# A change to a kernel

A Trainium2 kernel in Tile for eight cores. Each change is traced through the code before it is run; then its result is given, and at the end why.

## The inputs

From the reference program:

~~~python
kernel_name = 'mk_xattn_ffn_d2_seqx_r4_407cd9'
~~~

The reference program's inputs, by name, type and shape, before any split over the cores:

~~~text
x: bfloat16 [2, 1024, 256]
ctx_1024: bfloat16 [2, 77, 256]
L0_xattn_w_q: bfloat16 [256, 256]
L0_xattn_w_kv: bfloat16 [256, 32]
L0_xattn_w_concat: bfloat16 [256, 256]
L0_ffn_router_w: bfloat16 [8, 256]
L0_ffn_gate_w: bfloat16 [8, 1024, 256]
L0_ffn_up_w: bfloat16 [8, 1024, 256]
L0_ffn_down_w: bfloat16 [8, 256, 1024]
L1_xattn_Wq: bfloat16 [256, 256]
L1_xattn_bq: bfloat16 [256]
L1_xattn_Wk: bfloat16 [256, 256]
L1_xattn_bk: bfloat16 [256]
L1_xattn_Wv: bfloat16 [256, 256]
L1_xattn_bv: bfloat16 [256]
L1_ffn_gate_w: bfloat16 [8, 256]
L1_ffn_w1: bfloat16 [8, 256, 256]
L1_ffn_w2: bfloat16 [8, 256, 256]
L1_ffn_w3: bfloat16 [8, 256, 256]
L1_ffn_w1s: bfloat16 [1, 256, 256]
L1_ffn_w2s: bfloat16 [1, 256, 256]
L1_ffn_w3s: bfloat16 [1, 256, 256]
~~~

## The kernel

This version passes the check below.

~~~python
import numpy as np
import concourse.bass as bass
from concourse import mybir
F32 = mybir.dt.float32
F16 = mybir.dt.float16
BF16 = mybir.dt.bfloat16
I32 = mybir.dt.int32
ALU = mybir.AluOpType
AF = mybir.ActivationFunctionType
AX = mybir.AxisListType
ENG = mybir.EngineType
GROUP = [list(range(8))]
J, JP = 77, 80
PAY = 272
def input_shard_spec():
    all8 = ("core_a", "core_b", "hbm")
    return {
        "x": ("core_a", ("core_b", "hbm"), None),
        "ctx_1024": ("core_a", None, None),
        "L0_ffn_gate_w": (all8, None, None),
        "L0_ffn_up_w": (all8, None, None),
        "L0_ffn_down_w": (all8, None, None),
    }
def const_table():
    p = np.arange(128)
    t = np.zeros((128, 434), np.float16)
    t[:, :128] = np.eye(128)
    t[:, 128:136] = 0.25 * (p[:, None] // 16 == np.arange(8)[None, :])
    row = 128 * np.arange(5)[None, :] + p[:, None]
    m = (row[:, :, None] // JP == np.arange(8)[None, None, :]) & (row[:, :, None] % JP < J)
    t[:, 136:176] = m.reshape(128, 40)
    t[:, 176:304] = p[:, None] < p[None, :]
    t[:, 304:432] = p[None, :]
    t[:, 432] = p
    t[:, 433] = p + 128
    return t
def bc(ap, axis, n):
    shape = list(ap.shape)
    shape.insert(axis, n)
    return ap.unsqueeze(axis).broadcast_to(shape)
def kernel(tc, ins, outs):
    nc = tc.nc
    V, S, T, G = nc.vector, nc.scalar, nc.tensor, nc.gpsimd
    out = outs[0]
    from contextlib import ExitStack
    with ExitStack() as es:
        pool = es.enter_context(tc.sbuf_pool(name="main", bufs=1))
        wk = es.enter_context(tc.sbuf_pool(name="work", bufs=2))
        def sb(name, shape, dt):
            return pool.tile(shape, dt, name=name)
        x_sb = sb("x_sb", [128, 2, 256], BF16)
        nc.sync.dma_start(out=x_sb[:], in_=ins["x"][0].rearrange("(t p) d -> p t d", p=128))
        table = nc.inline_tensor(const_table(), name="consts")
        cst = sb("cst", [128, 434], F16)
        S.dma_start(out=cst[:], in_=table[:, :])
        sel_table = nc.inline_tensor(np.repeat(np.eye(16, dtype=np.float16)[:, :, None], 128, axis=2).reshape(16, 2048), name="sel_consts")
        sel16 = sb("sel16", [128, 16, 128], F16)
        G.memset(sel16[:], 0.0)
        ctx = sb("ctx", [J, 256], BF16)
        nc.sync.dma_start(out=ctx[:], in_=ins["ctx_1024"][0])
        wkv = sb("wkv", [128, 2, 32], BF16)
        S.dma_start(out=wkv[:], in_=ins["L0_xattn_w_kv"].rearrange("(k p) n -> p k n", p=128))
        def load_sq(name, eng):
            t = sb(name, [128, 2, 256], BF16)
            eng.dma_start(out=t[:], in_=ins[name].rearrange("(k p) n -> p k n", p=128))
            return t
        wq = load_sq("L0_xattn_w_q", nc.sync)
        wc = load_sq("L0_xattn_w_concat", nc.sync)
        rw = sb("rw", [16, 256], BF16)
        nc.sync.dma_start(out=rw[0:8, :], in_=ins["L0_ffn_router_w"][:, :])
        nc.sync.dma_start(out=rw[8:16, :], in_=ins["L1_ffn_gate_w"][:, :])
        gw = sb("gw", [128, 8, 256], BF16)
        uw = sb("uw", [128, 8, 256], BF16)
        dw = sb("dw", [128, 2, 1024], BF16)
        nc.sync.dma_start(out=gw[:], in_=ins["L0_ffn_gate_w"][0].rearrange("(c p) d -> p c d", p=128))
        nc.sync.dma_start(out=uw[:], in_=ins["L0_ffn_up_w"][0].rearrange("(c p) d -> p c d", p=128))
        nc.sync.dma_start(out=dw[:], in_=ins["L0_ffn_down_w"][0].rearrange("(c p) d -> p c d", p=128))
        wq1 = load_sq("L1_xattn_Wq", nc.sync)
        wk1 = load_sq("L1_xattn_Wk", nc.sync)
        wv1 = load_sq("L1_xattn_Wv", nc.sync)
        bkv = sb("bkv", [1, 512], BF16)
        nc.sync.dma_start(out=bkv[:, 0:256], in_=ins["L1_xattn_bk"][:].unsqueeze(0))
        nc.sync.dma_start(out=bkv[:, 256:512], in_=ins["L1_xattn_bv"][:].unsqueeze(0))
        bq = sb("bq", [128, 2], BF16)
        nc.sync.dma_start(out=bq[:], in_=ins["L1_xattn_bq"][:].rearrange("(k p) -> p k", p=128))
        nc.sync.dma_start(out=sel16[0:16].rearrange("p k t -> p (k t)"), in_=sel_table[:, :])
        w1 = sb("w1", [128, 9, 2, 256], BF16)
        w3 = sb("w3", [128, 9, 2, 256], BF16)
        w2 = sb("w2", [128, 9, 2, 256], BF16)
        for t, r, s in ((w1, "L1_ffn_w1", "L1_ffn_w1s"), (w3, "L1_ffn_w3", "L1_ffn_w3s"), (w2, "L1_ffn_w2", "L1_ffn_w2s")):
            nc.sync.dma_start(out=t[:, 8], in_=ins[s][0].rearrange("(k p) n -> p k n", p=128))
            nc.sync.dma_start(out=t[:, 0:8], in_=ins[r].rearrange("e (k p) n -> p e k n", p=128))
        id16 = cst[:, 0:128]
        kmask = cst[:, 128:136]
        vmask = cst[:, 136:176].rearrange("p (k h) -> p k h", k=5)
        tri = cst[:, 176:304]
        iota = cst[:, 304:432]
        wz = sb("wz", [128, 512], BF16)
        V.memset(wz[:], 0.0)
        tiny = sb("tiny", [128, 1], F32)
        V.memset(tiny[:], 0.0)
        S.activation(tiny[:], tiny[:], AF.Exp)
        mhalf = sb("mhalf", [128, 1], F32)
        G.memset(mhalf[:], -0.5)
        ctxTr = sb("ctxTr", [128, 2, 3, JP], BF16)
        G.memset(ctxTr[:, :, :, J:JP], 0.0)
        kexp = sb("kexp", [128, 8, JP], F16)
        G.memset(kexp[:, :, J:JP], 0.0)
        e_sb = [sb(f"e_sb{u}", [128, 8, JP], F16) for u in range(4)]
        for u in range(4):
            G.memset(e_sb[u][:, :, J:JP], 0.0)
        idb = sb("idb", [128, 128], BF16)
        onesq = sb("onesq", [128, 128], F16)
        onesb = sb("onesb", [1, 128], BF16)
        iotap = sb("iotap", [128, 2], F32)
        ones16 = sb("ones16", [128, 16], F32)
        incl0 = sb("incl0", [128, 1], F32)
        pid = V.partition_id()
        mine = [sb(f"mine{t}", [128, PAY], F16) for t in range(2)]
        every = [sb(f"every{t}", [128, 8, PAY], F16) for t in range(2)]
        hT = sb("hT", [128, 2, 256], F16)
        xc = sb("xc", [128, 2, 2048 + 128], F16)
        y = sb("y", [128, 18, 256], BF16)
        def bn(xin):
            st = wk.tile([128, 6], F32, name="bn_st")
            V.bn_stats(st[:], xin)
            return st
        def stats(xin, r_out, st=None):
            st = st or bn(xin)
            mv = wk.tile([128, 2], F32, name="bn_mv")
            V.bn_aggr(mv[:], st[:])
            ve = wk.tile([128, 1], F32, name="bn_ve")
            G.tensor_scalar(ve[:], mv[:, 1:2], 1e-5, None, ALU.add)
            return mv, G.tensor_tensor(r_out, ve[:], mhalf[:], ALU.pow)
        prT = sb("prT", [128, 128], F16)
        G.memset(prT[:], 0.0)
        scT = [sb(f"scT{t}", [128, 128], F16) for t in range(2)]
        for t in range(2):
            G.memset(scT[t][:], 0.0)
        gT = sb("gT", [128, 2, 1024], BF16)
        uT = sb("uT", [128, 2, 1024], BF16)
        dT = sb("dT", [128, 8, 256], BF16)
        rwT = sb("rwT", [128, 2, 16], BF16)
        x1h = [sb(f"x1h{t}", [128, 256], F16) for t in range(2)]
        x1l = [sb(f"x1l{t}", [128, 256], F16) for t in range(2)]
        G1 = sb("G1", [128, 2, J], F16)
        G1r = sb("G1r", [128, 2, J], F16)
        c1 = sb("c1", [128, J], F32)
        v1 = sb("v1", [J, 256], F16)
        with tc.psum_pool(name="psA", bufs=2) as ps, ExitStack() as late:
            early = ExitStack()
            pss = early.enter_context(tc.psum_pool(name="psS", bufs=2))
            def pt(shape, dt, tag="t"):
                return ps.tile(shape, dt, name=tag, tag=tag)
            junk = pss.tile([128, 2, 512], F32, name="sps")
            for i in range(8):
                T.matmul(junk[:, i % 2], wz[:, 0:128], wz[:], start=True, stop=True)
            V.tensor_copy(idb[:], id16)
            r0 = [sb(f"r0_{t}", [128, 1], F32) for t in range(2)]
            h0 = [wk.tile([128, 256], F16, name="h0") for t in range(2)]
            for t in range(2):
                mv, _ = stats(x_sb[:, t], r0[t][:])
                V.tensor_scalar(h0[t][:], x_sb[:, t], mv[:, 0:1], None, ALU.subtract)
            h0T = sb("h0T", [128, 2, 256], F16)
            hps = pt([128, 2, 2, 128], F16)
            for t in range(2):
                for k in range(2):
                    T.transpose(hps[:, k, t], h0[t][:, k * 128:(k + 1) * 128], id16)
            S.copy(h0T[:].rearrange("p k t -> p (k t)"), hps[:].rearrange("p k a b -> p (k a b)"))
            cps = pt([128, 2, JP], BF16)
            for k in range(2):
                T.transpose(cps[:, k, 0:J], ctx[:, k * 128:(k + 1) * 128], idb[0:J, 0:J])
            V.tensor_copy(ctxTr[:, :, :, 0:J], bc(cps[:, :, 0:J], 2, 3))
            wkr = sb("wkr", [128, 2, 8, 16], BF16)
            G.tensor_copy(wkr[:], bc(wkv[:, :, 0:16], 2, 8))
            kps = pt([128, J], F32)
            for k in range(2):
                T.matmul(kps[:], wkr[:, k].rearrange("p r d -> p (r d)"), ctxTr[:, k, 0, 0:J], start=k == 0, stop=k == 1)
            qps = pt([128, 2, 256], F32)
            for m in range(2):
                for k in range(2):
                    T.matmul(qps[:, m], wq[:, k, m * 128:(m + 1) * 128], h0T[:, k], start=k == 0, stop=k == 1)
            for i in range(2):
                T.matmul(junk[:, i], wz[:, 0:128], h0T[:].rearrange("p k t -> p (k t)"), start=True, stop=True)
            ctxw = ctxTr[:].rearrange("p k r j -> p k (r j)")
            V.tensor_tensor(kexp[:, :, 0:J], bc(kps[:], 1, 8), bc(kmask, 2, J), ALU.mult)
            qT = sb("qT", [128, 2, 256], F16)
            for m in range(2):
                S.copy(qT[:, m], qps[:, m])
            vexp = sb("vexp", [128, 5, 8, 17], F16)
            ops = [None, None]
            def scores(u):
                t, hf = u // 2, u % 2
                sps = pss.tile([128, 2, 512], F32, name="sps")
                for b in range(2):
                    T.matmul(sps[:, b, 0:4 * JP], qT[:, hf, t * 128:(t + 1) * 128], kexp[:, 4 * b:4 * b + 4].rearrange("p h j -> p (h j)"), start=True, stop=True)
                sv = sps[:, :, 0:4 * JP].rearrange("p b (h j) -> p b h j", h=4)
                nm = wk.tile([128, 8], F16, name="nm")
                V.tensor_reduce(nm[:].rearrange("p (b h) -> p b h", b=2), sv[:, :, :, 0:J], AX.X, ALU.max, negate=True)
                for b in range(2):
                    T.matmul(sv[:, b, :, 0:J], id16, bc(nm[:, 4 * b:4 * b + 4], 2, J), start=False, stop=True, skip_group_check=True)
                S.activation(e_sb[u][:].rearrange("p (b h) j -> p b h j", b=2)[:, :, :, 0:J], sv[:, :, :, 0:J], AF.Exp, scale=r0[t][:])
            def values(u):
                t, hf = u // 2, u % 2
                if hf == 0:
                    ops[t] = pt([128, 16, 17], F32, "o")
                eps = pt([128, 5, 128], F16)
                ef = e_sb[u][:].rearrange("p h j -> p (h j)")
                for k5 in range(5):
                    T.transpose(eps[:, k5], ef[:, k5 * 128:(k5 + 1) * 128], id16)
                eT = wk.tile([128, 5, 128], F16, name="eT")
                (S.copy if hf == 0 else V.tensor_copy)(eT[:], eps[:])
                for k5 in range(5):
                    T.matmul(ops[t][:, 8 * hf:8 * hf + 8].rearrange("p h d -> p (h d)"), eT[:, k5], vexp[:, k5].rearrange("p h d -> p (h d)"), start=k5 == 0, stop=k5 == 4)
            lps = [None, None]
            xps = [None, None]
            def tail(t):
                ri = wk.tile([128, 16], F32, name="ri")
                V.reciprocal(ri[:], ops[t][:, :, 16])
                o16 = wk.tile([128, 16, 16], F16, name="o16")
                V.tensor_tensor(o16[:], ops[t][:, :, 0:16], bc(ri[:], 2, 16), ALU.mult)
                otp = pt([128, 2, 128], F16)
                for k in range(2):
                    T.transpose(otp[:, k], o16[:].rearrange("p h d -> p (h d)")[:, k * 128:(k + 1) * 128], id16)
                oT = wk.tile([128, 2, 128], F16, name="oT")
                V.tensor_copy(oT[:], otp[:])
                xps[t] = pt([128, 256], F32, "o")
                T.matmul(xps[t][:], idb[:], x_sb[:, t], start=True, stop=False)
                for k in range(2):
                    T.matmul(xps[t][:], oT[:, k], wc[:, k], start=False, stop=k == 1)
                r1 = wk.tile([128, 1], F32, name="r1")
                mv, _ = stats(xps[t][:], r1[:])
                h1 = wk.tile([128, 256], F16, name="h1")
                V.tensor_scalar(h1[:], xps[t][:], mv[:, 0:1], None, ALU.subtract)
                S.mul(mine[t][:, 0:256], h1[:], r1[:])
                htp = pt([128, 2, 128], F16)
                for k in range(2):
                    T.transpose(htp[:, k], h1[:, k * 128:(k + 1) * 128], id16)
                V.tensor_copy(hT[:, :, t * 128:(t + 1) * 128], htp[:])
                lps[t] = pt([128, 8], F32)
                for k in range(2):
                    T.matmul(lps[t][:], hT[:, k, t * 128:(t + 1) * 128], rwT[:, k, 0:8], start=k == 0, stop=k == 1)
                m8 = wk.tile([128, 8], F32, name="m8")
                V.max(m8[:], lps[t][:])
                V.tensor_scalar(mine[t][:, 256:264], lps[t][:], m8[:, 1:2], None, ALU.is_ge)
                nm1 = wk.tile([128, 1], F32, name="nm1")
                V.tensor_scalar(nm1[:], m8[:, 0:1], r1[:], -1.0, ALU.mult, ALU.mult)
                last = S.activation(mine[t][:, 264:272], lps[t][:], AF.Exp, bias=nm1[:], scale=r1[:])
                if t == 1:
                    with tc.issue_after(last.ins):
                        S.activation(tiny[:], tiny[:], AF.Silu)
                x1f = wk.tile([128, 256], F32, name="x1f")
                S.copy(x1f[:], xps[t][:])
                S.copy(x1h[t][:], xps[t][:])
                G.tensor_tensor(x1l[t][:], x1f[:], x1h[t][:], ALU.subtract)
            scores(0)
            scores(1)
            vps = pt([128, 5, 16], F32)
            for k5 in range(5):
                o = (128 * k5) % JP
                for k in range(2):
                    T.matmul(vps[:, k5], ctxw[:, k, o:o + 128], wkv[:, k, 16:32], start=k == 0, stop=k == 1)
            G.tensor_copy(vexp[:, :, :, 16], vmask)
            vsb = sb("vsb", [128, 5, 16], F16)
            S.copy(vsb[:], vps[:])
            G.tensor_tensor(vexp[:, :, :, 0:16], bc(vsb[:], 2, 8), bc(vmask, 3, 16), ALU.mult)
            values(0)
            scores(2)
            values(1)
            scores(3)
            rps = pt([128, 2, 16], BF16)
            for k in range(2):
                T.transpose(rps[:, k], rw[:, k * 128:(k + 1) * 128], idb[0:16, 0:16])
            S.copy(rwT[:], rps[:])
            values(2)
            tail(0)
            values(3)
            early.close()
            psw = late.enter_context(tc.psum_pool(name="psW", bufs=3))
            tail(1)
            G.memset(onesq[:], 1.0)
            G.memset(onesb[:], 1.0)
            G.memset(ones16[:], 1.0)
            G.memset(incl0[:], 0.0)
            G.tensor_copy(iotap[:], cst[:, 432:434])
            for c in range(4):
                for k in range(2):
                    G.memset(xc[:, k, c * 544:(c + 1) * 544], 0.0)
            for src, dst in ((gw, gT), (uw, uT)):
                for k in range(2):
                    for hb in range(2):
                        wps = psw.tile([128, 4, 128], BF16, name="wps")
                        for c in range(4):
                            T.transpose(wps[:, c], src[:, 4 * hb + c, k * 128:(k + 1) * 128], idb[:])
                        S.copy(dst[:, k, hb * 512:(hb + 1) * 512], wps[:].rearrange("p c i -> p (c i)"))
            for hb in range(4):
                wps = psw.tile([128, 4, 128], BF16, name="wps")
                for c in range(2):
                    for oc in range(2):
                        T.transpose(wps[:, 2 * c + oc], dw[:, oc, (2 * hb + c) * 128:(2 * hb + c + 1) * 128], idb[:])
                S.copy(dT[:, 2 * hb:2 * hb + 2].rearrange("p c o -> p (c o)"), wps[:].rearrange("p c i -> p (c i)"))
        with tc.collective(replica_groups=GROUP, shared_outs=[every[0][:], every[1][:]], sems=2) as cc:
            for t in range(2):
                inc = cc.remote_dma_broadcast_einops(every[t][:], mine[t][:], remote_sem=cc.sems[t], repeat="R p f -> S p R f")
                cc.wait_inc(cc.sems[t], inc, acquire=[every[t][:]])
        ysend = [sb(f"ysend{t}", [128, 8, 256], BF16) for t in range(2)]
        yrecv = [sb(f"yrecv{t}", [128, 8, 256], BF16) for t in range(2)]
        wdiag = [sb(f"wd{t}", [128, 8, 128], F16) for t in range(2)]
        scat = sb("scat", [128, 2, 16, 128], BF16)
        with tc.psum_pool(name="psF", bufs=2) as ps, tc.psum_pool(name="psY", bufs=2) as psy, tc.sbuf_pool(name="ffn", bufs=3) as fp:
            junk = psy.tile([128, 512], F32, name="junk", bufs=1)
            m16 = sb("m16", [128, 16], F16)
            lp = sb("lp", [128, 16], F32)
            incl = sb("incl", [128, 17], F32)
            V.memset(incl[:, 0:1], 0.0)
            oi = sb("oi", [128, 48], I32)
            why = "prefix counts of at most 2048 tokens"
            def gather(t):
                ks = slice(8 * t, 8 * t + 8)
                V.tensor_copy(m16[:, ks].unsqueeze(2), every[t][:, :, 256:264][:, :, bass.ds(pid, 1)])
                rk = ps.tile([128, 2, 8], F32, name="rk", tag="pos", bufs=1)
                T.matmul(rk[:, 1], onesq[:], m16[:, ks], start=True, stop=True)
                T.matmul(rk[:, 0], tri, m16[:, ks], start=True, stop=True)
                V.tensor_tensor_scan(incl[:, 8 * t + 1:8 * t + 9], ones16[:, 0:8], rk[:, 1], incl[:, 8:9] if t else incl0[:], ALU.mult, ALU.add)
                V.tensor_copy(oi[:, ks], incl[:, ks])
                V.scalar_tensor_tensor(lp[:, ks], rk[:, 0], 1.0, m16[:, ks], ALU.add, ALU.mult)
                V.tensor_scalar(lp[:, ks], lp[:, ks], -1.0, None, ALU.add)
                offs = nc.values_load_multi_w_load_instructions(oi[0:1, ks], engines=[ENG.Activation], min_val=0, max_val=2048, skip_runtime_bounds_check_because=why)[1]
                for r in range(8):
                    s_k = fp.tile([128, 128], F16, name="s_k", bufs=8)
                    V.tensor_scalar(s_k[:], iota, lp[:, 8 * t + r:8 * t + r + 1], None, ALU.is_equal)
                    gk = (ps, psy)[r % 2].tile([128, 2, 128], F32, name="gk", tag=("up", "yp")[r % 2])
                    for dk in range(2):
                        T.matmul(gk[:, dk], every[t][:, r, dk * 128:(dk + 1) * 128], s_k[:], start=True, stop=True)
                    T.matmul(junk[:, 0:256], s_k[:], every[t][:, r, 0:256], start=True, stop=True)
                    S.copy(xc[:, :, bass.ds(offs[r], 128)], gk[:])
            with tc.manual_schedule(engines={ENG.PE}):
                gather(0)
                gather(1)
            V.tensor_copy(oi[:, 16:17], incl[:, 16:17])
            V.tensor_scalar(oi[:, 32:48], oi[:, 0:16], 7, None, ALU.logical_shift_right)
            def slots():
                om = sb("om", [128, 16], I32)
                V.tensor_scalar(om[:], oi[:, 0:16], 127, None, ALU.bitwise_and)
                pr = sb("pr", [128, 16], F32)
                G.tensor_copy(pr[:], om[:])
                G.tensor_tensor(pr[:], pr[:], lp[:], ALU.add)
                pr1 = sb("pr1", [128, 16], F32)
                G.tensor_scalar(pr1[:], pr[:], 1.0, None, ALU.add)
                G.tensor_tensor(pr1[:], pr1[:], m16[:], ALU.mult)
                pr16 = sb("pr16", [128, 16], F16)
                G.tensor_scalar(pr16[:], pr1[:], -1.0, None, ALU.add)
                prp = ps.tile([16, 128], F16, name="prp", tag="pos", bufs=1)
                T.transpose(prp[:], pr16[:], id16)
                S.copy(prT[0:16, :], prp[:])
            def scat_part(g, prT):
                bp = psy.tile([128, 4, 128], F32, name="bp", tag="yp")
                for i in range(4):
                    T.matmul(bp[:, i], sel16[:, 4 * g + i], prT[:], start=True, stop=True)
                bs16 = fp.tile([128, 512], F16, name="bs16")
                S.copy(bs16[:], bp[:].rearrange("p k t -> p (k t)"))
                for w in range(2):
                    V.tensor_scalar(scat[:, w, 4 * g:4 * g + 4].rearrange("p k t -> p (k t)"), bs16[:], iotap[:, w:w + 1], None, ALU.is_equal)
            def weights():
                em = sb("em", [128, 16, 8], F16)
                for t in range(2):
                    V.tensor_tensor(em[:, 8 * t:8 * t + 8], every[t][:, :, 264:272], every[t][:, :, 256:264], ALU.mult)
                dn = sb("dn", [128, 16], F32)
                V.tensor_reduce(dn[:], em[:], AX.X, ALU.add)
                V.reciprocal(dn[:], dn[:])
                wn = sb("wn", [128, 16, 8], F16)
                V.tensor_tensor(wn[:], em[:], bc(dn[:], 2, 8), ALU.mult)
                stp = ps.tile([128, 2, 128], F32, name="stp", tag="pos", bufs=1)
                for t in range(2):
                    T.matmul(stp[:, 0, 64 * t:64 * t + 64], onesq[:], every[t][:, :, 256:264], start=True, stop=True)
                T.matmul(stp[:, 1], onesq[:], wn[:].rearrange("p k e -> p (k e)"), start=True, stop=True)
                allst = sb("allst", [128, 2, 8], F32)
                V.tensor_reduce(allst[:], stp[:].rearrange("p s (k e) -> p s e k", e=8), AX.X, ALU.add)
                cnt = sb("cnt", [128, 8], F32)
                V.tensor_scalar(cnt[:], allst[:, 0], 1.0, None, ALU.max)
                V.reciprocal(cnt[:], cnt[:])
                mw = sb("mw", [128, 8], F32)
                V.tensor_tensor(mw[:], cnt[:], allst[:, 1], ALU.mult)
                for t in range(2):
                    wt = sb(f"wt{t}", [128, 8], F16)
                    G.tensor_tensor(wt[:], mine[t][:, 256:264], mw[:], ALU.mult)
                    G.tensor_tensor(wdiag[t][:], bc(id16, 1, 8), bc(wt[:], 2, 128), ALU.mult)
            def ffn(c0, n, between=None):
                h = fp.tile([128, 8, 512], BF16, name="hh", bufs=2)
                for hc in range(8):
                    gp = ps.tile([128, 512], F32, name="gp")
                    up = ps.tile([128, 512], F32, name="up")
                    for k in range(2):
                        T.matmul(gp[:, 0:n], gT[:, k, hc * 128:(hc + 1) * 128], xc[:, k, c0:c0 + n], start=k == 0, stop=k == 1)
                    for k in range(2):
                        T.matmul(up[:, 0:n], uT[:, k, hc * 128:(hc + 1) * 128], xc[:, k, c0:c0 + n], start=k == 0, stop=k == 1)
                    sg = fp.tile([128, 512], BF16, name="sg")
                    S.activation(sg[:, 0:n], gp[:, 0:n], AF.Silu)
                    V.tensor_tensor(h[:, hc, 0:n], up[:, 0:n], sg[:, 0:n], ALU.mult)
                    if between:
                        between(hc)
                for q in range((n + 255) // 256):
                    w = min(2, n // 128 - 2 * q)
                    yp = psy.tile([128, 2, 256], F32, name="yp")
                    for t in range(w):
                        for hc in range(8):
                            o = q * 256 + t * 128
                            T.matmul(yp[:, t], h[:, hc, o:o + 128], dT[:, hc], start=hc == 0, stop=hc == 7)
                    j = c0 // 128 + 2 * q
                    (S.copy if q else V.tensor_copy)(y[:, j:j + w], yp[:, 0:w])
            j0s = nc.values_load_multi_w_load_instructions(oi[0:1, 32:48], engines=[ENG.PE], min_val=0, max_val=16, skip_runtime_bounds_check_because=why)[1]
            wqT = sb("wqT", [128, 2, 256], BF16)
            k1T = sb("k1T", [128, 2, J], F16)
            def keys1():
                wps = ps.tile([128, 4, 128], BF16, name="lk", tag="pos", bufs=1)
                for ek in range(2):
                    for dk in range(2):
                        T.transpose(wps[:, 2 * ek + dk], wq1[:, dk, ek * 128:(ek + 1) * 128], idb[:])
                S.copy(wqT[:].rearrange("p k d -> p (k d)"), wps[:].rearrange("p k d -> p (k d)"))
                kp = ps.tile([128, 2, J], F32, name="lk", tag="pos", bufs=1)
                for ek in range(2):
                    for dk in range(2):
                        T.matmul(kp[:, ek], wk1[:, dk, ek * 128:(ek + 1) * 128], ctxTr[:, dk, 0, 0:J], start=dk == 0, stop=False)
                    T.matmul(kp[:, ek], bkv[:, ek * 128:(ek + 1) * 128], onesb[:, 0:J], start=False, stop=True)
                S.copy(k1T[:], kp[:])
                vp = ps.tile([J, 256], F32, name="lk", tag="pos", bufs=1)
                for dk in range(2):
                    T.matmul(vp[:], ctxTr[:, dk, 0, 0:J], wv1[:, dk], start=dk == 0, stop=False)
                T.matmul(vp[:], onesb[:, 0:J], bkv[:, 256:512], start=False, stop=True)
                S.copy(v1[:], vp[:])
            def scores1():
                gp = ps.tile([128, 2, J], F32, name="lk", tag="pos", bufs=1)
                for dk in range(2):
                    for ek in range(2):
                        T.matmul(gp[:, dk], wqT[:, ek, dk * 128:(dk + 1) * 128], k1T[:, ek], start=ek == 0, stop=ek == 1)
                S.mul(G1r[:], gp[:], 0.0625)
                cp = ps.tile([128, J], F32, name="lk", tag="pos", bufs=1)
                for ek in range(2):
                    T.matmul(cp[:], bq[:, ek:ek + 1].broadcast_to([128, 128]), k1T[:, ek], start=ek == 0, stop=ek == 1)
                S.mul(c1[:], cp[:], 0.0625)
                sp = ps.tile([128, J], F32, name="lk", tag="pos", bufs=1)
                for dk in range(2):
                    T.matmul(sp[:], onesq[:], G1r[:, dk], start=dk == 0, stop=dk == 1)
                for dk in range(2):
                    V.scalar_tensor_tensor(G1[:, dk], sp[:], -1.0 / 256, G1r[:, dk], ALU.mult, ALU.add)
            ntok = nc.values_load(oi[0:1, 16:17], min_val=0, max_val=2048, skip_runtime_bounds_check_because=why)
            G.memset(y[:, 4:18], 0.0)
            slots()
            def between(hc):
                if hc in (1, 2, 3, 4):
                    scat_part(hc - 1, prT)
                if hc == 4:
                    keys1()
                if hc == 5:
                    weights()
                if hc == 6:
                    scores1()
            ffn(0, 512, between)
            with tc.If(ntok > 512):
                ffn(512, 256)
            with tc.If(ntok > 768):
                ffn(768, 128)
            with tc.If(ntok > 896):
                ffn(896, 128)
            with tc.If(ntok > 1024, preferred_fallthrough_block=False):
                ffn(1024, 512)
                ffn(1536, 512)
            def scatter(t):
                for rp in range(4):
                    pl, tag = ((psy, "yp"), (ps, "gp"), (ps, "up"))[(4 * t + rp) % 3]
                    yp = pl.tile([128, 2, 256], F32, name="ys", tag=tag)
                    for i in range(2):
                        k = 8 * t + 2 * rp + i
                        for w in range(2):
                            T.matmul(yp[:, i], scat[:, w, k], y[:, bass.ds(j0s[k] + w, 1)].rearrange("p j d -> p (j d)"), start=w == 0, stop=w == 1)
                    last = (S.copy if rp % 2 else V.tensor_copy)(ysend[t][:, 2 * rp:2 * rp + 2], yp[:])
                return last
            scatter(0)
            last = scatter(1)
            with tc.issue_after(last.ins):
                S.activation(tiny[:], tiny[:], AF.Exp)
        h3T = [sb(f"h3T{t}", [128, 2, 128], F16) for t in range(2)]
        fin = [sb(f"fin{t}", [128, 256], BF16) for t in range(2)]
        gath = [sb(f"gath{t}", [128, 8, 256], BF16) for t in range(2)]
        with tc.psum_pool(name="psX", bufs=1) as psx, tc.psum_pool(name="psB", bufs=1) as psb, tc.psum_pool(name="psG", bufs=3) as ps, tc.sbuf_pool(name="ffn1", bufs=3) as fp:
            xp = [psx.tile([128, 256], F32, name=f"xp{t}") for t in range(2)]
            def pt(shape, dt):
                return psb.tile(shape, dt, name="t", tag="t", bufs=3)
            def residual(t):
                T.matmul(xp[t][:], id16, x1h[t][:], start=True, stop=False)
                T.matmul(xp[t][:], id16, x1l[t][:], start=False, stop=False)
            pows, exps = [None, None], [None, None]
            junk1 = ps.tile([128, 2, 2, 128], F32, name="gu")
            def warm():
                T.matmul(junk1[:].rearrange("p a b c -> p (a b c)"), wz[:, 0:128], wz[:], start=True, stop=True)
            gu = {}
            def gate_up(t, e, xs):
                gu[t, e] = ps.tile([128, 2, 2, 128], F32, name="gu")
                for w, o in ((w1, 0), (w3, 1)):
                    for m in range(2):
                        for k in range(2):
                            T.matmul(gu[t, e][:, o, m], w[:, e, k, m * 128:(m + 1) * 128], xs[:, k], start=k == 0, stop=k == 1)
            def attention(t):
                for e in range(8):
                    T.matmul(xp[t][:], wdiag[t][:, e], yrecv[t][:, e], start=False, stop=e == 7)
                h2 = wk.tile([128, 256], F16, name="h2")
                S.copy(h2[:], xp[t][:])
                st = bn(xp[t][:])
                warm()
                yield
                htp = pt([128, 2, 128], F16)
                for k in range(2):
                    T.transpose(htp[:, k], h2[:, k * 128:(k + 1) * 128], id16)
                h2T = wk.tile([128, 2, 128], F16, name="h2T")
                V.tensor_copy(h2T[:], htp[:])
                r2 = wk.tile([128, 1], F32, name="r2")
                pows[t] = stats(None, r2[:], st)[1]
                warm()
                yield
                sp = pt([128, J], F32)
                for k in range(2):
                    T.matmul(sp[:], h2T[:, k], G1[:, k], start=k == 0, stop=k == 1)
                s1 = wk.tile([128, J], F32, name="s1")
                V.scalar_tensor_tensor(s1[:], sp[:], r2[:], c1[:], ALU.mult, ALU.add)
                nm = wk.tile([128, 1], F32, name="nmb")
                V.tensor_reduce(nm[:], s1[:], AX.X, ALU.max, negate=True)
                warm()
                yield
                sm = wk.tile([128, 1], F32, name="smb")
                e1 = wk.tile([128, J], F32, name="e1")
                S.activation(e1[:], s1[:], AF.Exp, bias=nm[:], accum_out=sm[:])
                V.reciprocal(sm[:], sm[:])
                p1 = wk.tile([128, JP], F16, name="p1")
                V.tensor_scalar(p1[:, 0:J], e1[:], sm[:], None, ALU.mult)
                yield
                pp = pt([J, 128], F16)
                T.transpose(pp[:], p1[:, 0:J], id16)
                pT = wk.tile([J, 128], F16, name="pT")
                V.tensor_copy(pT[:], pp[:])
                warm()
                yield
                T.matmul(xp[t][:], pT[:], v1[:], start=False, stop=True, skip_group_check=True)
                r3 = wk.tile([128, 1], F32, name="r3")
                mv, _ = stats(xp[t][:], r3[:])
                h3 = wk.tile([128, 256], F16, name="h3")
                V.tensor_scalar(h3[:], xp[t][:], mv[:, 0:1], r3[:], ALU.subtract, ALU.mult)
                warm()
                yield
                htp = pt([128, 2, 128], F16)
                for k in range(2):
                    T.transpose(htp[:, k], h3[:, k * 128:(k + 1) * 128], id16)
                V.tensor_copy(h3T[t][:], htp[:])
                warm()
                yield
                lp = pt([128, 8], F32)
                for k in range(2):
                    T.matmul(lp[:], h3T[t][:, k], rwT[:, k, 8:16], start=k == 0, stop=k == 1)
                m8 = wk.tile([128, 8], F32, name="m8b")
                V.max(m8[:], lp[:])
                el = wk.tile([128, 8], F32, name="el")
                den = wk.tile([128, 1], F32, name="den")
                nm1 = wk.tile([128, 1], F32, name="nm1")
                V.tensor_scalar(nm1[:], m8[:, 0:1], -1.0, None, ALU.mult)
                exps[t] = S.activation(el[:], lp[:], AF.Exp, bias=nm1[:], accum_out=den[:])
                gate_up(t, 8, h3T[t])
                yield
                V.reciprocal(den[:], den[:])
                mk = wk.tile([128, 8], F32, name="mk")
                V.tensor_scalar(mk[:], lp[:], m8[:, 1:2], den[:], ALU.is_ge, ALU.mult)
                sc = wk.tile([128, 8], F16, name="sc16")
                V.tensor_tensor(sc[:], mk[:], el[:], ALU.mult)
                yield
                scp = pt([8, 128], F16)
                T.transpose(scp[:], sc[:], id16)
                V.tensor_copy(scT[t][0:8, :], scp[:])
            def finish(t, e):
                g = gu[t, e]
                sg = fp.tile([128, 256], BF16, name="sg1")
                with tc.issue_after(exps[1].ins):
                    S.activation(sg[:], g[:, 0].rearrange("p a b -> p (a b)"), AF.Silu)
                h = fp.tile([128, 2, 128], BF16, name="h1e")
                V.tensor_tensor(h[:].rearrange("p a b -> p (a b)"), g[:, 1].rearrange("p a b -> p (a b)"), sg[:], ALU.mult)
                for m in range(2):
                    T.matmul(xp[t][:], h[:, m], w2[:, e, m], start=False, stop=True, skip_group_check=True)
            def ffn1(t):
                finish(t, 8)
                for g in range(2):
                    bp = pt([128, 4, 128], F32)
                    for i in range(4):
                        T.matmul(bp[:, i], sel16[:, 4 * g + i], scT[t][:])
                    bs = fp.tile([128, 4, 128], F16, name="bs")
                    S.copy(bs[:], bp[:])
                    for i in range(4):
                        e = 4 * g + i
                        xs = fp.tile([128, 2, 128], F16, name="xs")
                        V.tensor_tensor(xs[:], h3T[t][:], bc(bs[:, i], 1, 2), ALU.mult)
                        gate_up(t, e, xs)
                        finish(t, e)
                V.tensor_copy(fin[t][:], xp[t][:])
            residual(0)
            residual(1)
            with tc.collective(replica_groups=GROUP, shared_outs=[yrecv[0][:], yrecv[1][:]], sems=2) as cc:
                inc = [None, None]
                for t in range(2):
                    inc[t] = cc.remote_dma_broadcast_einops(yrecv[t][:], ysend[t][:], remote_sem=cc.sems[t], rearrange="R p S f -> S p R f")
                cc.wait_inc(cc.sems[0], inc[0], acquire=[yrecv[0][:]])
                with tc.manual_schedule(engines={ENG.PE, ENG.DVE, ENG.Activation}):
                    a, b = attention(0), attention(1)
                    for _ in range(3):
                        next(a)
                    with tc.issue_after(pows[0].ins):
                        cc.wait_inc(cc.sems[1], inc[1], acquire=[yrecv[1][:]])
                    live = [b, a]
                    while live:
                        for g in list(live):
                            if next(g, live) is live:
                                live.remove(g)
            last = exps[1]
            with tc.issue_after(last.ins):
                S.activation(tiny[:], tiny[:], AF.Silu)
            ffn1(0)
            ffn1(1)
        with tc.collective(replica_groups=GROUP, shared_outs=[gath[0][:], gath[1][:]], sems=2) as cc:
            for t in range(2):
                inc = cc.remote_dma_broadcast_einops(gath[t][:], fin[t][:], remote_sem=cc.sems[t], repeat="R p f -> S p R f")
                cc.wait_inc(cc.sems[t], inc, acquire=[gath[t][:]])
        for t in range(2):
            for b in range(2):
                (S if b else nc.sync).dma_start(
                    out=out[b].rearrange("(r t p) d -> t p r d", r=4, p=128)[t],
                    in_=gath[t][:, 4 * b:4 * b + 4],
                )
~~~

## The check

Each version is built for the chip and then run in the instruction-level simulator with its race detector on. The run must end, and the outputs must be finite and agree with the reference within bounds. A version can fail by a data race, a semaphore race, a deadlock, NaN or inf, wrong values, a read of memory that it has not written, or a refusal by the build. The simulator fills memory that was never written with NaN and refuses most reads of bytes that still belong to an earlier tile. Tile gives a tile its slot at its first write; tiles of one tag take their slots in the order in which the code first writes them, while other ready work may be reordered; a deadlock over slots is found when the kernel is built.

## Change 1, to the kernel above

~~~diff
--- before.py
+++ after.py
@@ -130,8 +130,8 @@
             mv = wk.tile([128, 2], F32, name="bn_mv")
             V.bn_aggr(mv[:], st[:])
             ve = wk.tile([128, 1], F32, name="bn_ve")
-            G.tensor_scalar(ve[:], mv[:, 1:2], 1e-5, None, ALU.add)
-            return mv, G.tensor_tensor(r_out, ve[:], mhalf[:], ALU.pow)
+            pass
+            return mv, G.tensor_scalar(r_out, mv[:, 1:2], 1e-5, -0.5, ALU.add, ALU.pow)
         prT = sb("prT", [128, 128], F16)
         G.memset(prT[:], 0.0)
         scT = [sb(f"scT{t}", [128, 128], F16) for t in range(2)]
~~~

### Trace

1. The diff has one hunk, inside `stats`. `G.tensor_scalar(ve[:], mv[:, 1:2], 1e-5, None, ALU.add)` becomes `pass`. The return of `G.tensor_tensor(r_out, ve[:], mhalf[:], ALU.pow)` becomes `G.tensor_scalar(r_out, mv[:, 1:2], 1e-5, -0.5, ALU.add, ALU.pow)`. Touched are tag `bn_ve` (work pool, bufs 2, `[128, 1]` F32), tag `bn_mv`, the tile `mhalf`, and the outputs `r0[t]`, `r1`, `r2`, `r3`. No PSUM, semaphore or index changes.

2. Is the arithmetic the same? Before, ve = var + 1e-5 and r = ve ** mhalf, with `mhalf` filled by `G.memset(mhalf[:], -0.5)`. After, op0 is add with 1e-5 and op1 is pow with -0.5, applied in the order that the argument list gives: (var + 1e-5) ** -0.5. Swapped operands would give (-0.5) to a power, which is NaN, so the order matters. The call form `V.tensor_scalar(nm1[:], m8[:, 0:1], r1[:], -1.0, ALU.mult, ALU.mult)` shows in, scalar1, scalar2, op0, op1. Likewise `V.tensor_scalar(h3[:], xp[t][:], mv[:, 0:1], r3[:], ALU.subtract, ALU.mult)` has the shape (x - mean) * r, with the tensor on the left. The base of the pow is therefore var + 1e-5, which is positive. The values agree up to rounding of an intermediate that was F32 in `ve` anyway.

3. Are the operands legal on this engine? `mv` and every `r_out` are SBUF tiles: `r0_t` from `main`, and `r1`, `r2`, `r3` from `work`. The Trainium skill's GPSIMD page forbids PSUM access there; no PSUM operand appears, since within `stats` `xps[t]` and `xp[t]` are read only by `V.bn_stats` in `bn`. Both scalars are immediates and both shapes are `[128, 1]`. The same engine already runs `G.tensor_scalar` with add and `G.tensor_tensor` with pow. Whether pow may stand as the second op of a two-op `tensor_scalar` there is not stated by the Trainium skill; every ingredient is used in the printed code except this pairing. A small doubt remains, with no line showing a refusal.

4. Who writes the input first? `V.bn_aggr(mv[:], st[:])` writes both columns, and column 1 is the variance that the removed add read. Trips: t=0 gives `r0_0`, t=1 gives `r0_1`, then `r1` for tail(0) and tail(1), then `r2` and `r3` for each attention. The read crosses from VectorE to GpSimd; Tile records the dependency from the tile access and emits the wait, as it did for the add.

5. Does slot reuse of `bn_mv` change? It has bufs 2, and the third call takes the slot of the first. The release depends on all accessors: the GpSimd instruction and, where present, the `V.tensor_scalar(... mv[:, 0:1] ...)`. Both kinds of reader existed before, so the set of engines is unchanged. In the `r2` call only GpSimd reads `mv`. A VectorE `bn_aggr` waiting for an old GpSimd read depends on a short instruction whose sole inputs come from earlier VectorE work, so no cycle forms even under `manual_schedule(engines={ENG.PE, ENG.DVE, ENG.Activation})`.

6. What becomes of `ve`? `wk.tile([128, 1], F32, name="bn_ve")` still runs, but nothing writes or reads it. A slot comes at the first write, so it never takes one and cannot block a later tile of its tag, which also has no writes. No NaN is read through it. `mhalf` stays written and unread, which is harmless.

7. Does the returned handle still serve? `pows[t] = stats(None, r2[:], st)[1]` is used as `with tc.issue_after(pows[0].ins)`. The return is now the `tensor_scalar` instruction, still on GpSimd. `last.ins` in `scatter`, where `last` comes from `S.copy` or `V.tensor_copy`, and `exps[1].ins` show that instruction builders return such handles. The edge therefore still orders the block's GpSimd instructions behind the `r2` power. By then `pows[0]` has been set, because three `next(a)` trips run first and the second sets it.

8. Do the removed pair's neighbours lose an ordering? The GpSimd read of `ve` after its write was within one engine and both are gone. The readers of `r_out` (such as `S.activation(... scale=r0[t][:])`, `S.mul(mine[t]..., r1[:])`, the `r2` `scalar_tensor_tensor`) depend on the tile, whose writer is now the fused instruction. Tile makes those waits.

9. Weighing: no race, slot or value fault was found. The riskiest access is the GpSimd write of `r_out` by add then pow, closed by the argument order seen in `V.tensor_scalar(nm1[:], ...)` and by `V.bn_aggr(mv[:], st[:])` supplying the variance. The remaining doubt is a builder refusal of the op pairing. A pass is expected.

Verdict before the run: it passes the check (chance of passing: 90 in 100).

### Result

The version was refused by the build.

~~~text
AssertionError: tensor_scalar on nc.gpsimd: op0=add and op1=pow must each be one of bypass, add, subtract, mult, max, min, is_equal, is_gt, is_ge, is_le, is_lt, the Pool engine's TENSOR_SCALAR op set (neuron-cc: NCC_IXCG966 "Instruction engine check failed (Pool)"; a bit-vector op pair is a Vector-engine-only form there, NCC_IBIR766). not_equal and the bit-vector ops run on nc.vector.tensor_scalar; divide, pow, mod and abs_max on neither engine's tensor_scalar
~~~

## Trying a fix

The message refuses `op0=add and op1=pow` in `tensor_scalar on nc.gpsimd`. The fused return in `stats` brings it about. Add is in the Pool set that the message lists; pow is not, and the message puts pow on neither engine's `tensor_scalar`. Step 3 of the trace doubted only the pairing. Moving the fused call to `V` would therefore fail too. The earlier `G.tensor_tensor` with `mhalf` is a different form, which the passing kernel uses. A repair that keeps one Pool instruction and no `ve` can supply pow in that form and add 1e-5 before it. Adding 1e-5 in place on `mv[:, 1:2]` with `V.tensor_scalar`, right after `V.bn_aggr`, does so. All statistics share `stats`, so no other place needs mending.

~~~diff
--- before.py
+++ after.py
@@ -130,7 +130,6 @@
             mv = wk.tile([128, 2], F32, name="bn_mv")
             V.bn_aggr(mv[:], st[:])
-            ve = wk.tile([128, 1], F32, name="bn_ve")
-            pass
-            return mv, G.tensor_scalar(r_out, mv[:, 1:2], 1e-5, -0.5, ALU.add, ALU.pow)
+            V.tensor_scalar(mv[:, 1:2], mv[:, 1:2], 1e-5, None, ALU.add)
+            return mv, G.tensor_tensor(r_out, mv[:, 1:2], mhalf[:], ALU.pow)
         prT = sb("prT", [128, 128], F16)
         G.memset(prT[:], 0.0)
~~~

Both instruction forms are already in the passing kernel, so the refusal should go. The Pool power reads only column 1 after the in-place add, and later readers of the mean read column 0, which the add leaves alone. Tile orders `bn_aggr`, the add and the power. The added VectorE instruction depends only on VectorE work before it, so the manual schedule gains no cycle. The small risk is a changed schedule exposing another ordering fault. Chance of passing: 94 in 100.

The patched version passed the check.

The run confirms that an add on VectorE followed by pow in `G.tensor_tensor` passes the build and the simulator; the patched version was not run on a chip. The patch cures the fault. It keeps one Pool instruction per call and drops `ve`, but gives up the single fused instruction: VectorE gains an in-place add, and `mhalf` is read again. Every caller goes through `stats`, so no other place needs mending.

## Why change 1 failed

The rule that decides the case comes from the build's message: both ops of a Pool `tensor_scalar` are checked against that instruction's own op set, whatever other instructions of the engine accept. The message names no line; every call of `stats` has the same pair of ops, so the build would likely stop at the first, the one for `r0[0]`. Before the change, an add with `None` as its second scalar and no second op, and a `tensor_tensor` for the power, with the exponent in the tile that `G.memset(mhalf[:], -0.5)` fills, kept pow out of every `tensor_scalar`.

On a chip. The build refuses this version, so no program exists and nothing reaches a chip.

The trace in hindsight. Step 3 went wrong. It asked whether pow may be the second op of a two-op `tensor_scalar`, and then took the absence of a printed refusal as reassurance: "with no line showing a refusal". It rested on pow being accepted in `tensor_tensor` on the same engine, which says nothing of `tensor_scalar`. The pairing with add was not the obstacle; pow itself was.

The printed code gave a hint. `mhalf` is a whole tile, allocated and filled only to carry a constant exponent into a `tensor_tensor`, while 1e-5 goes in as an immediate. Every other `G.tensor_scalar` in the kernel uses add, and before the change no `tensor_scalar` on any engine used pow. That is suggestive, not proof; the op list itself is only in the message.

Step 9 named this doubt but still expected a pass, and put the greatest risk in the write of `r_out`. Steps 2 and 4 to 8, on the arithmetic, slots, the unused `ve` and the `issue_after` handle, have no bearing on the refusal. The run of the patched version does not test them for the fused form, since it has a separate add, no `ve`, and a `tensor_tensor` as the returned handle.

To carry over. When a change moves an op into another instruction form, such as a GpSimd `tensor_tensor` into a `tensor_scalar`, check each op against the op set of that instruction on that engine; pow being accepted in the one form says nothing of the other, and a constant kept in its own tile is a reason to suspect it.
